# A change to a kernel

A Trainium2 kernel in raw Bass. Each change is traced through the code before it is run; then its result is given, and at the end why.

## The inputs

From the reference program:

~~~python
kernel_name = 'mk_xattn_ffn_d2_seqx_r8_f35d84'
~~~

The reference program's inputs, by name, type and shape:

~~~text
x: float32 [32, 128, 128]
ctx_1024: float32 [32, 77, 128]
L0_xattn_Wq: float32 [128, 128]
L0_xattn_bq: float32 [128]
L0_xattn_Wk: float32 [128, 128]
L0_xattn_bk: float32 [128]
L0_xattn_Wv: float32 [128, 128]
L0_xattn_bv: float32 [128]
L0_xattn_Wo: float32 [128, 128]
L0_xattn_bo: float32 [128]
L0_ffn_Wg: float32 [128, 16]
L0_ffn_w1: float32 [16, 128, 512]
L0_ffn_w2: float32 [16, 512, 128]
L1_ffn_W_up: float32 [512, 128]
L1_ffn_W_down: float32 [128, 512]
L1_ffn_W_q: float32 [512, 128]
L1_ffn_keys: float32 [4, 64, 2, 64]
L1_ffn_down_embed: float32 [512, 128]
L1_ffn_up_embed: float32 [512, 128]
~~~

## The kernel

This version passes the check below. Parts that the changes do not touch are left out, as marked.

~~~python
from contextlib import ExitStack
import numpy as np
import concourse.bass as bass
from concourse import mybir
F32 = mybir.dt.float32
BF16 = mybir.dt.bfloat16
U32 = mybir.dt.uint32
ALU = mybir.AluOpType
ACT = mybir.ActivationFunctionType
AXX = mybir.AxisListType.X
P = 128
D = 128
NT = 32
BT = 4
TT = 2 * BT
NB = NT // BT
NI = NB // 2
TK = 77
HEADS_A = 16
DH = D // HEADS_A
KJ = TK // HEADS_A
KA = KJ * HEADS_A
NE = 16
CAP = NT * P // NE
F = 512
FC = F // P
NBUF = 4
HP = 4
NK = 64
TOP = 8
PE_N = 512
XI = PE_N // NK
LATE = 4
SUMS = TOP + (TOP - 1) * LATE
DENSE = XI * NK
WIDE = DENSE + SUMS
ROOM = WIDE + SUMS
HD = 1
LAST_HEADS = (1, 2, 3, 0)
EPS = 1e-5
MASKED = -1e30
DUMP = NT * P
class Steps:
    def __init__(self, eng, sem):
        self.eng, self.sem, self.n = eng, sem, 0
    def turn(self):
        self.eng.sem_clear(self.sem)
        self.n = 0
    def mark(self, ins):
        ins.then_inc(self.sem, 1)
        self.n += 1
        return self.n
    def need(self, n):
        self.eng.wait_ge(self.sem, n)
    def __call__(self, ins):
        self.need(self.mark(ins))
def program(nc, a):
    with ExitStack() as ctx:
        def sb(name, shape, dt=F32):
# ... lines 60 to 66 stand in the diff
        ctx_t = sb("ctx_t", [P, NT, TK])
        ident = sb("ident", [P, P])
        head_mask = sb("head_mask", [P, KA])
        before = sb("before", [P, P], BF16)
        ones_bf = sb("ones_bf", [P, P], BF16)
        causal = sb("causal", [P, TK])
        expert_less = sb("expert_less", [P, NE])
        centre = sb("centre", [P, P])
        dump_row = sb("dump_row", [P, NT])
        minus_half = sb("minus_half", [P, TT])
        eps1 = sb("eps1", [P, 1])
        eps_d = sb("eps_d", [P, 1])
        arena = sb("arena", [P, 4, HP * ROOM])
        vv = [arena[:, p, :].rearrange("p (h w) -> p h w", h=HP) for p in two]
        pp = [arena[:, 2 + p, 0:HP * WIDE].rearrange("p (h w) -> p h w", h=HP) for p in two]
        zeros = arena[:, 2, 0:1024]
        he = [arena[:, 0, p * FC * CAP:(p + 1) * FC * CAP].rearrange("p (c s) -> p c s", c=FC) for p in two]
        xe = [arena[:, 1, b * CAP:(b + 1) * CAP].rearrange("p (s d) -> p s d", s=2) for b in range(NBUF)]
        xe_t = [arena[:, 1, (NBUF + p) * CAP:(NBUF + p + 1) * CAP] for p in two]
        ye = [arena[:, 1, (NBUF + 2 + p) * CAP:(NBUF + 3 + p) * CAP].rearrange("p (s d) -> p s d", s=2) for p in two]
        xh_t = [arena[:, 3, p * BT * P:(p + 1) * BT * P].rearrange("p (b t) -> p b t", b=BT) for p in two]
        wq = sb("wq", [P, D])
        wk_t = sb("wk_t", [P, D])
        wv_t = sb("wv_t", [P, D])
        wo_t = sb("wo_t", [P, D])
        bq = sb("bq", [P, 1])
        bk = sb("bk", [P, 1])
        bv = sb("bv", [P, 1])
        bo_rows = sb("bo_rows", [KA, D])
        wg = sb("wg", [P, NE])
        wg_c = sb("wg_c", [P, NE])
        bq_rows = sb("bq_rows", [P, P])
        w_up_t = sb("w_up_t", [P, F])
        w_down_t = sb("w_down_t", [P, FC, D])
        down_t = sb("down_t", [P, PE_N])
        up_e = sb("up_e", [P, FC, D])
        wq1 = sb("wq1", [P, HP, D])
        keys1 = sb("keys1", [P, HP, NK])
        z1 = sb("z1", [P, 2 * HP * NK])
        gate = sb("gate", [P, NT])
        gather_row = sb("gather_row", [P, NT])
        bn = sb("bn", [P, TT, 6])
        bn2 = sb("bn2", [P, TT, 6])
        mv, mv2 = sb("mv", [P, TT, 2]), sb("mv2", [P, TT, 2])
        ve, rstd, nb, ve2, rstd2, nb2 = (sb(n, [P, TT]) for n in "ve rstd nb ve2 rstd2 nb2".split())
        xn = [sb(f"xn{p}", [P, BT, D]) for p in two]
        xn_t = [sb(f"xn_t{p}", [P, BT, P]) for p in two]
        km = [sb(f"km{p}", [P, BT, KA]) for p in two]
        vm = [sb(f"vm{p}", [P, BT, KA]) for p in two]
        gk = [sb(f"gk{p}", [P, BT, KA]) for p in two]
        uv = [sb(f"uv{p}", [KA, BT, D]) for p in two]
        smax = [sb(f"smax{p}", [P, BT * HEADS_A]) for p in two]
        ssum = [sb(f"ssum{p}", [P, BT * HEADS_A]) for p in two]
        attn = [sb(f"attn{p}", [P, BT, KA]) for p in two]
        attn_t = [sb(f"attn_t{p}", [KA, BT, P]) for p in two]
        xh = [sb(f"xh{p}", [P, BT, D]) for p in two]
# ... lines 123 to 136 left out
        w2 = [sb(f"w2_{b}", [P, FC, D]) for b in range(NBUF)]
        made_row = sb("made_row", [P, NT], U32)
        yg = [sb(f"yg{p}", [P, BT, D]) for p in two]
        rows_of = [xh, yg]
        sc = [sb(f"sc{p}", [P, BT, TK]) for p in two]
        cmax = [sb(f"cmax{p}", [P, BT]) for p in two]
        csum = [sb(f"csum{p}", [P, BT]) for p in two]
        cbias, cscale, cve2, cve3, crstd, cnb = ([sb(f"{n}{p}", [P, BT]) for p in two] for n in "cbias cscale cve2 cve3 crstd cnb".split())
        cbn2, cbn3 = ([sb(f"{n}{p}", [P, BT, 6]) for p in two] for n in "cbn2 cbn3".split())
        cmv2, cmv3 = ([sb(f"{n}{p}", [P, BT, 2]) for p in two] for n in "cmv2 cmv3".split())
        p_t = [sb(f"p_t{p}", [TK, BT, P]) for p in two]
        x3_t = sb("x3_t", [P, NT, P])
        first = [sb(f"first{p}", [P, HP, 3 * TOP]) for p in two]
        sim_y = [sb(f"sim_y{p}", [P, HP - 1, NK]) for p in two]
        picked_all = sb("picked", [P, 2, HP * WIDE])
        picked = [picked_all[:, p, :].rearrange("p (h w) -> p h w", h=HP) for p in two]
        made_x = picked_all[:, :, :].rearrange("p o w -> p (o w)")[:, 0:NT * D].rearrange("p (n d) -> p n d", n=NT)
        xt = [sb(f"xt{p}", [P, P]) for p in two]
        h1 = [sb(f"h1{p}", [P, FC, P]) for p in two]
        near = [sb(f"near{p}", [P, HP, 3 * TOP]) for p in two]
        best = [sb(f"best{p}", [P, HP, TOP]) for p in two]
        bexp = [sb(f"bexp{p}", [P, HP, TOP]) for p in two]
        bsum = [sb(f"bsum{p}", [P, HP]) for p in two]
        w_t = [sb(f"w_t{p}", [P, FC, P]) for p in two]
        wts_kv, wts_a, wts_d, wts_z, ctx_in = map(sem, "wts_kv wts_a wts_d wts_z ctx_in".split())
        held, cleared = sem("held"), sem("cleared")
        consts, pool_steps, dve_steps, act_steps = sem("consts"), sem("pool_steps"), sem("dve_steps"), sem("act_steps")
        x_in = [sem(f"x_in{p}") for p in two]
        zeroed = sem("zeroed")
        z_mm, z_ready = sem("z_mm"), sem("z_ready")
        (stat1_ready, rstd1_ready, stat2_ready, rstd2_ready, xn_ready, xnt_mm, xnt_ready, kv_mm, km_ready, vm_ready, g_mm, g_ready, u_mm, u_ready,
         sc_mm, shift_ready, exp_ready, attn_ready, at_mm, at_ready, o_mm, x1_ready, xh_ready, xht_mm, xht_ready,
         lg_mm, lshift_ready, lexp_ready, oh_ready, carry_ready, loc_mm, loc_read, loc_ready, rows_ready, wg_mm, wg_ready) = map(sem, (
            "stat1_ready rstd1_ready stat2_ready rstd2_ready xn_ready xnt_mm xnt_ready kv_mm km_ready vm_ready g_mm g_ready u_mm u_ready "
            "sc_mm shift_ready exp_ready attn_ready at_mm at_ready o_mm x1_ready xh_ready xht_mm xht_ready "
            "lg_mm lshift_ready lexp_ready oh_ready carry_ready loc_mm loc_read loc_ready rows_ready wg_mm wg_ready").split())
        scattered = [[sem(f"scattered{n}{p}") for p in two] for n in two]
        w_in = [sem(f"w_in{b}") for b in range(NBUF)]
        xe_in = [sem(f"xe_in{b}") for b in range(NBUF)]
        xet_mm, xet_ready, h_mm, h_lo, h_hi, y_mm, y_ready = map(sem, "xet_mm xet_ready h_mm h_lo h_hi y_mm y_ready".split())
        y_out = [sem(f"y_out{p}") for p in two]
        made_row_ready = sem("made_row_ready")
        gathered = [sem(f"gathered{n}") for n in range(NB)]
        cc_mm, cc_ready = sem("cc_mm"), sem("cc_ready")
        (x2_ready, cstat2_ready, crstd2_ready, cstat3_ready, crstd3_ready, cxnt_mm, cxnt_ready, csc_mm, cmax_ready, cbias_ready, cexp_ready, cpt_mm,
         cpt_ready, co_mm, x3_ready, croot3_ready) = map(sem, (
            "x2_ready cstat2_ready crstd2_ready cstat3_ready crstd3_ready cxnt_mm cxnt_ready csc_mm cmax_ready cbias_ready cexp_ready cpt_mm "
            "cpt_ready co_mm x3_ready croot3_ready").split())
        (down_mm, xt3_mm, xt3_ready, cxh_ready, sim_mm, sim_ready, score_mm, up_mm, h1_ready, near_ready, vv_ready,
         best_ready, own_ready, bexp_ready, norm_ready, pp_ready, picked_ready, weighed, silu_ready, tail_ready, wt_mm,
         out_mm, x4_ready) = map(sem, (
            "down_mm xt3_mm xt3_ready cxh_ready sim_mm sim_ready score_mm up_mm h1_ready near_ready vv_ready "
            "best_ready own_ready bexp_ready norm_ready pp_ready picked_ready weighed silu_ready tail_ready wt_mm "
            "out_mm x4_ready").split())
        xt_in = [sem(f"xt_in{p}") for p in two]
# ... lines 192 to 197 stand in the diff
            return sims(p)[:, 0][:, :, TOP]
        stored = [sem(f"stored{p}") for p in two]
        ctx_row = ctx_t[:, :, :].rearrange("p n k -> p (n k)")
        pieces = [(lo, min(lo + 512, NT * TK)) for lo in range(0, NT * TK, 512)]
        block = ctx.enter_context(nc.Block())
        FIRST = 0
        def load_expert(eng, e, b):
            eng.dma_start(w1[b][:, :], a["w1"][bass.ds(e, 1), :, :].rearrange("o m f -> m (o f)")).then_inc(w_in[b], 16)
            eng.dma_start(w2[b][:, :, :], a["w2"][bass.ds(e, 1), :, :].rearrange("o (c f) m -> f (o c) m", c=FC)
                          ).then_inc(w_in[b], 16)
        x_rows = a["x"].rearrange("b t d -> t b d")
        out_rows = a["out"].rearrange("b t d -> t b d")
        def begin(eng, sems, by=1):
            for s in sems:
                eng.sem_inc(s, by)
        def hold(eng, s, value):
            eng.wait_ge(s, value)
            eng.sem_inc(held, 1)
        @block.sync
        def _(sp):
            begin(sp, (*x_in, *xe_in, *y_out, *xt_in), 16)
            def load_blocks(i):
                for p in two:
                    sp.wait_ge(x_in[p], 16 + 32 * i)
                    sp.dma_start(x_all[:, bass.ds(i * TT + p * BT, BT), :],
                                 x_rows[:, bass.ds(i * TT + p * BT, BT), :]).then_inc(x_in[p], 16)
                    sp.dma_start(ctx_t[:, bass.ds(i * TT + p * BT, BT), :],
                                 a["ctx_t"][:, bass.ds(i * TT + p * BT, BT), :]).then_inc(x_in[p], 16)
            load_blocks(0)
            load_blocks(1)
            sp.dma_start(wq1[:, :, :], a["w_q"].rearrange("(c q) d -> q c d", q=P)).then_inc(wts_z, 16)
            sp.dma_start(keys1[:, :, :], a["keys"]).then_inc(wts_z, 16)
            for b in range(NBUF):
                load_expert(sp, b, b)
            sp.dma_start(ctx_nat[:, :, :], a["ctx"].rearrange("b k d -> k b d")).then_inc(ctx_in, 16)
            for t, src in ((w_up_t[:, :], a["w_up_t"]), (w_down_t[:, :, :], a["w_down_t"].rearrange("(c i) d -> i c d", c=FC)),
                           (down_t[:, :], a["down_t"]), (up_e[:, :, :], a["up_e"].rearrange("(c i) d -> i c d", c=FC))):
                sp.dma_start(t, src).then_inc(wts_d, 16)
            with sp.Fori(2, NI) as i:
                load_blocks(i)
            for n in two:
                for p in two:
                    sp.wait_ge(scattered[n][p], 16 * BT * (NI // 2))
            def load_slots(i, b):
                sp.wait_ge(xe_in[b], 16 + 16 * i)
                sp.dma_start(xe[b][:, :, :],
                             a["slots"][bass.ds(i * NBUF * CAP + b * CAP, CAP), :].rearrange("(s p) d -> p s d", p=P)
                             ).then_inc(xe_in[b], 16)
            def experts(i, more):
                for b in range(NBUF):
                    if more:
                        sp.wait_ge(xet_mm, 1 + NBUF * i + b + 1)
                        load_slots(i + 1, b)
# ... lines 251 to 253 left out
                    if more:
# ... lines 255 to 260 left out
            def load_d(i):
                for p in two:
                    sp.wait_ge(up_mm, 1 + 2 * i)
                    sp.wait_ge(xt_in[p], 16 + 16 * i)
                    sp.dma_start(xt[p][:, :], x3_t[:, bass.ds(i * 2 + p, 1), :].rearrange("d o t -> d (o t)")
                                 ).then_inc(xt_in[p], 16)
            def store_d(i):
                for p in two:
                    sp.wait_ge(x4_ready, 1 + 2 * i + p + 1)
# ... lines 270 to 283 left out
        def _(pool):
# ... lines 285 to 290 left out
            step(pool.affine_select(out=hm, in_=hm, compare_op=ALU.is_ge, fill=0.0, base=0,
                                    pattern=[[0, KJ], [-DH, HEADS_A]], channel_multiplier=1))
            step(pool.affine_select(out=hm, in_=hm, compare_op=ALU.is_ge, fill=0.0, base=DH - 1,
# ... lines 294 to 296 left out
            step(pool.memset(eps_d[:, :], EPS * D))
            step(pool.tensor_scalar(centre[:, :], ident[:, :], -1.0 / D, None, ALU.add))
            pool.nop().then_inc(consts, 1)
            step(pool.memset(before[:, :], 1.0))
            step(pool.affine_select(out=before[:, :], in_=before[:, :], compare_op=ALU.is_ge, fill=0.0, base=-1,
# ... lines 302 to 304 left out
            step(pool.affine_select(out=causal[:, :], in_=causal[:, :], compare_op=ALU.is_ge, fill=MASKED, base=0,
# ... lines 306 to 310 left out
            def roots1(i):
# ... lines 312 to 314 left out
                step(pool.tensor_scalar(ve[:, :], mv[:, :, 1], EPS, None, ALU.add))
                step(pool.tensor_tensor(rstd[:, :], ve[:, :], minus_half[:, :], ALU.pow))
                step(pool.tensor_tensor(nb[:, :], mv[:, :, 0], rstd[:, :], ALU.mult))
                pool.tensor_scalar(nb[:, :], nb[:, :], -1.0, None, ALU.mult).then_inc(rstd1_ready, 1)
            def roots2(i):
# ... lines 320 to 322 left out
                step(pool.tensor_scalar(ve2[:, :], mv2[:, :, 1], EPS, None, ALU.add))
                step(pool.tensor_tensor(rstd2[:, :], ve2[:, :], minus_half[:, :], ALU.pow))
                step(pool.tensor_tensor(nb2[:, :], mv2[:, :, 0], rstd2[:, :], ALU.mult))
                pool.tensor_scalar(nb2[:, :], nb2[:, :], -1.0, None, ALU.mult).then_inc(rstd2_ready, 1)
            def counts(i):
                pool.wait_ge(oh_ready, i + 1)
                step(pool.tensor_tensor(oh_sums[:, :, :], onehot[:, 0:BT, :], onehot[:, BT:TT, :], ALU.add))
                step(pool.tensor_tensor(oh_sums[:, 0:2, :], oh_sums[:, 0:2, :], oh_sums[:, 2:4, :], ALU.add))
                step(pool.tensor_tensor(oh_sums[:, 0, :], oh_sums[:, 0, :], oh_sums[:, 1, :], ALU.add))
                pool.wait_ge(loc_mm, i + 1)
                pool.tensor_tensor(carry[:, :], carry[:, :], oh_sums[:, 0, :], ALU.add).then_inc(carry_ready, 1)
            def rows(i):
# ... lines 335 to 338 left out
                step(pool.tensor_scalar(row_f[:, :], e_less[:, :], float(CAP), float(NE * CAP), ALU.mult, ALU.add))
                step(pool.tensor_tensor(gather_row[:, tiles], row_f[:, :], loc[:, :], ALU.add))
                step(pool.tensor_tensor(row_f[:, :], gather_row[:, tiles], dump_row[:, tiles], ALU.subtract))
                step(pool.tensor_tensor(row_f[:, :], row_f[:, :], valid[:, :], ALU.mult))
                step(pool.tensor_tensor(row_f[:, :], row_f[:, :], dump_row[:, tiles], ALU.add))
# ... lines 344 to 376 left out
            def biases3(g):
# ... lines 378 to 381 left out
                step(pool.tensor_tensor(cnb[p][:, :], cmv3[p][:, :, 0], crstd[p][:, :], ALU.mult))
                pool.tensor_scalar(cnb[p][:, :], cnb[p][:, :], -1.0, None, ALU.mult).then_inc(crstd3_ready, 1)
# ... lines 384 to 394 left out
            def sums(i, p):
                pool.wait_ge(near_ready, 2 * i + p + 1)
                pool.tensor_tensor(vv[p][:, 0:HP - 1, 0:DENSE].rearrange("p h (i j) -> p h i j", i=XI),
                                   near[p][:, 0:HP - 1, TOP:2 * TOP].unsqueeze(3).broadcast_to([P, HP - 1, XI, NK]),
                                   sim_y[p][:, :, :].unsqueeze(2).broadcast_to([P, HP - 1, XI, NK]),
                                   ALU.add).then_inc(vv_ready, 1)
            def weigh(i, p):
                pool.wait_ge(pp_ready, 2 * i + p + 1)
                pool.wait_ge(picked_ready, 1 + 2 * i + p + 1)
                pool.tensor_tensor(pp[p][:, :, :], pp[p][:, :, :], picked[p][:, :, :], ALU.mult).then_inc(weighed, 1)
# ... lines 405 to 413 left out
            pool.wait_ge(picked_ready, 1 + NT)
            for h in LAST_HEADS:
                pool.tensor_tensor(pp[1][:, h, :], pp[1][:, h, :], picked[1][:, h, :], ALU.mult).then_inc(weighed, 1)
        @block.scalar
        def _(act):
# ... lines 419 to 423 left out
            for t, src in ((wq[:, :], a["wq"]), (wo_t[:, :], a["wo_t"]), (bq[:, :], a["bq"].rearrange("(e o) -> e o", o=1)),
                           (wg[:, :], a["wg"]),
                           (bo_rows[:, :], a["bo"].rearrange("(o e) -> o e", o=1).broadcast_to([KA, D]))):
# ... lines 427 to 429 left out
            def normalise(first, dst, scale, bias, done):
                for t in range(BT):
                    ins = act.activation(dst[:, t, :], x_all[:, first + t, :], ACT.Identity,
# ... lines 433 to 470 left out
            def turn(i, j, more):
                exps(i, 0)
                if j is not None:
# ... lines 474 to 478 left out
                if more:
# ... lines 480 to 482 left out
                if j is not None:
                    choice_exps(j)
                if more:
# ... lines 486 to 489 left out
                if more:
# ... lines 491 to 501 left out
            for n, (lo, hi) in enumerate(pieces):
                act.wait_ge(cc_mm, n + 1)
                copy(cc_ready, ctx_row[:, lo:hi], bank[(0, 2, 3, 4, 6)[n]][:, 0:hi - lo])
# ... lines 505 to 526 left out
            def roots2(g):
                p = g % 2
                act.wait_ge(cstat2_ready, g + 1)
                step(act.activation(cve2[p][:, :], cmv2[p][:, :, 1], ACT.Ln, bias=eps_d[:, 0:1], scale=float(D)))
# ... lines 531 to 586 left out
            def similarities(i, p):
                act.wait_ge(sim_mm, 2 * i + p + 1)
                if i is not FIRST:
                    act.wait_ge(vv_ready, 2 * i - 2 + p + 1)
                act.activation(first[p][:, :, TOP:2 * TOP], sims(p)[:, 0, :, NK - XI:NK], ACT.Copy)
                copy(sim_ready, sim_y[p][:, :, :], sims(p)[:, 1, 0:HP - 1])
            def hidden(i, p):
                act.wait_ge(up_mm, 1 + 2 * i + p + 1)
                act.activation(h1[p][:, :, :], bank[4 * p][:, :].rearrange("p (c t) -> p c t", c=FC), ACT.Silu
                               ).then_inc(h1_ready, 1)
            def best_exps(i):
                for p in two:
                    act.wait_ge(best_ready, 1 + 2 * i + p + 1)
                    act.activation(bexp[p][:, :, :], best[p][:, :, :], ACT.Exp).then_inc(bexp_ready, 1)
            def exps(i, p):
                act.wait_ge(best_ready, 1 + 2 * i + p + 1)
                if i is not FIRST:
# ... lines 604 to 606 left out
                act.activation(pp[p][:, :, :], vv[p][:, :, 0:WIDE], ACT.Exp).then_inc(pp_ready, 1)
# ... lines 608 to 613 left out
            def weights_out(i, p):
                act.wait_ge(wt_mm, 2 * i + p + 1)
                copy(wt_ready[p], w_t[p][:, :, :], bank[4 * p][:, :].rearrange("p (c t) -> p c t", c=FC))
            def turn(i, j, more):
                if j is not None:
# ... lines 619 to 621 left out
                if j is not None:
                    weights_out(j, 0)
                    weights_out(j, 1)
                if more:
# ... lines 626 to 630 left out
                if more:
# ... lines 632 to 651 left out
        def _(pe):
# ... lines 653 to 669 left out
            def values(i, p):
                pe.wait_ge(g_ready, 2 * i + p + 1)
                for t in range(BT):
                    ins = pe.matmul(bank[p][0:KA, t * D:(t + 1) * D], vm[p][:, t, :], wo_t[:, :], start=True, stop=True)
# ... lines 674 to 681 left out
            def scores(i, p):
# ... lines 683 to 698 left out
            def attention(i, p):
                pe.wait_ge(at_ready, 2 * i + p + 1)
                pe.wait_ge(u_ready, 2 * i + p + 1)
                for t in range(BT):
                    ins = pe.matmul(bank[4 + p][:, t * D:(t + 1) * D], attn_t[p][:, t, :], uv[p][:, t, :], start=True, stop=True)
# ... lines 704 to 720 left out
            def places(i):
# ... lines 722 to 724 left out
                for t in range(TT - 1):
                    left = TT - 1 - t
                    pe.matmul(o[:, (t + 1) * NE:].rearrange("p (b e) -> p b e", b=left), ones_bf[:, :],
                              onehot[:, t:t + 1, :].broadcast_to([P, left, NE]), start=False, stop=False)
                if i:
                    pe.wait_ge(carry_ready, i)
                pe.matmul(o.rearrange("p (b e) -> p b e", b=TT), ones_bf[:, :],
                          carry[:, :].unsqueeze(1).broadcast_to([P, TT, NE]), start=False, stop=True).then_inc(loc_mm, 1)
# ... lines 733 to 742 left out
            def turn(i, j, more):
                scores(i, 0)
                if j is not None:
                    places(j)
                values(i, 0)
                scores(i, 1)
# ... lines 749 to 751 left out
                if more:
# ... lines 753 to 755 left out
                if more:
                    keys_values(i + 1, 1)
                attention(i, 1)
                if more:
# ... lines 760 to 762 left out
                if more:
# ... lines 764 to 766 left out
                if more:
# ... lines 768 to 774 left out
            for s in two:
                for h in range(HP):
                    c, lo = s * 2 + h // 2, (h % 2) * NK
                    ins = pe.matmul(bank[1 + 4 * (h % 2)][:, c * NK:(c + 1) * NK], wq1[lo:lo + NK, c, :],
                                    keys1[lo:lo + NK, c, :], start=True, stop=True, skip_group_check=True)
                    ins.then_inc(z_mm, 1)
            for n, (lo, hi) in enumerate(pieces):
                pe.matmul(bank[(0, 2, 3, 4, 6)[n]][:, 0:hi - lo], centre[:, :], ctx_row[:, lo:hi],
# ... lines 783 to 786 left out
            with pe.Fori(0, NE // NBUF) as i:
# ... lines 788 to 793 left out
                def hidden(b):
                    pe.wait_ge(w_in[b], 32 * i + 32)
                    pe.wait_ge(xet_ready, 1 + NBUF * i + b + 1)
                    for c in range(FC):
# ... lines 798 to 800 left out
                def make(b):
# ... lines 802 to 804 left out
                    for s in two:
                        for c in range(FC):
                            ins = pe.matmul(bank[6 + b % 2][:, s * D:(s + 1) * D], he[b % 2][:, c, s * P:(s + 1) * P],
                                            w2[b][:, c, :], start=c == 0, stop=c == FC - 1)
# ... lines 809 to 830 left out
            def scores(g):
# ... lines 832 to 836 left out
                    ins = pe.matmul(bank[4 * p + 1][:, t * TK:(t + 1) * TK], xn_t[p][:, t, :], ctx_t[:, g * BT + t, :],
                                    start=True, stop=True)
                ins.then_inc(csc_mm, 1)
            def probabilities_t(g):
                p = g % 2
                pe.wait_ge(cexp_ready, g + 1)
                if g >= 2:
                    pe.wait_ge(cpt_ready, g - 1)
                for t in range(BT):
                    ins = pe.transpose(bank[4 * p + 2][0:TK, t * P:(t + 1) * P], sc[p][:, t, :], ident[:, :])
                ins.then_inc(cpt_mm, 1)
            def attention(g):
                p = g % 2
                pe.wait_ge(cpt_ready, g + 1)
                if g >= 2:
                    pe.wait_ge(xt3_ready, g - 1)
                for t in range(BT):
                    ins = pe.matmul(bank[4 * p + 3][:, t * D:(t + 1) * D], p_t[p][:, t, :], ctx_nat[:, g * BT + t, :],
                                    start=True, stop=True)
                ins.then_inc(co_mm, 1)
            def last_tokens_t(g):
                p = g % 2
                pe.wait_ge(x3_ready, g + 1)
                pe.wait_ge(cxh_ready, g + 1)
                for t in range(BT):
                    ins = pe.transpose(bank[4 * p + 3][:, t * P:(t + 1) * P], xh[p][:, t, :], ident[:, :])
                ins.then_inc(xt3_mm, 1)
            tokens_t(0)
            scores(0)
            tokens_t(1)
            probabilities_t(0)
            scores(1)
            for g in range(NB - 1):
                attention(g)
                if g:
                    last_tokens_t(g - 1)
                if g + 2 < NB:
                    tokens_t(g + 2)
                probabilities_t(g + 1)
                if g + 2 < NB:
                    scores(g + 2)
            attention(NB - 1)
            last_tokens_t(NB - 2)
            pe.wait_ge(wts_d, 64)
            def keys(i):
                for p in two:
                    pe.wait_ge(xt_in[p], 32 + 16 * i)
                    pe.wait_ge(best_ready, 1 + 2 * i - 2 + p + 1 if i is not FIRST else 1)
                    pe.matmul(bank[4 * p + 1][:, :], xt[p][:, :], z1[:, :], start=True, stop=True).then_inc(sim_mm, 1)
            def up(i, p):
                pe.wait_ge(h1_ready, 1 + 2 * i - 2 + p + 1 if i is not FIRST else 1)
                for c in range(FC):
                    ins = pe.matmul(bank[4 * p][:, c * P:(c + 1) * P], w_up_t[:, c * P:(c + 1) * P], xt[p][:, :],
                                    start=True, stop=True)
# ... lines 891 to 902 stand in the diff
                    pe.wait_ge(h1_ready, 1 + 2 * j + 2 + p + 1)
                for c in range(FC):
                    for h in range(HP):
                        n = P - 1 if c == FC - 1 and h > 0 else P
# ... lines 907 to 916 stand in the diff
                    back(j, 0)
                    back(j, 1)
                if more:
                    keys(i + 1)
                if j is not None:
                    add_experts(j, 0)
                    add_experts(j, 1)
                for p in two:
# ... lines 925 to 930 stand in the diff
            for p in two:
                scores(FIRST, p)
            for p in two:
# ... lines 934 to 939 stand in the diff
            turn(NT // 2 - 1, NT // 2 - 2, False)
            back(NT // 2 - 1, 0, more=False)
            pe.wait_ge(cleared, 1)
            for n, h in enumerate(LAST_HEADS):
                pe.wait_ge(silu_ready, NT + n)
                for c in range(FC):
                    if h == 0 and c == FC - 1:
                        pe.wait_ge(tail_ready, NT)
                    rows = P - 1 if c == FC - 1 and h > 0 else P
                    ins = pe.matmul(bank[4][0:rows, c * P:(c + 1) * P], pp[1][:, h, c * P:c * P + rows], ident[:, :],
# ... lines 950 to 956 stand in the diff
            step = Steps(dve, dve_steps)
            def own_tile(i, p, t):
                return x_all[:, i * TT + p * BT + t, :]
            def own_statistics(i, p, bn, mv, done):
                for t in range(BT):
                    ins = dve.bn_stats(bn[:, p * BT + t, :], own_tile(i, p, t))
                step(ins)
                for t in range(BT):
                    ins = dve.bn_aggr(mv[:, p * BT + t, :], bn[:, p * BT + t, :])
                ins.then_inc(done, 1)
            def statistics1(i, p):
                if i:
                    dve.wait_ge(rstd1_ready, i)
                hold(dve, x_in[p], 16 + 32 * i + 32)
                own_statistics(i, p, bn, mv, stat1_ready)
            def keys_values(i, p):
                dve.wait_ge(kv_mm, 2 * i + p + 1)
                if i:
                    dve.wait_ge(sc_mm, 2 * (i - 1) + p + 1)
                    dve.wait_ge(u_mm, 2 * (i - 1) + p + 1)
                kv = bank[p][:, :].rearrange("p (v b k) -> p v b k", v=2, b=BT)
                for v, (dst, bias, done) in enumerate(((km, bk, km_ready), (vm, bv, vm_ready))):
                    dve.scalar_tensor_tensor(out=dst[p][:, :, :], in0=kv[:, v], scalar=bias[:, 0:1],
                                             in1=head_mask[:, :].unsqueeze(1).broadcast_to([P, BT, KA]),
                                             op0=ALU.add, op1=ALU.mult).then_inc(done, 1)
            def values(i, p):
                dve.wait_ge(u_mm, 2 * i + p + 1)
                if i:
                    dve.wait_ge(o_mm, 2 * (i - 1) + p + 1)
                dve.scalar_tensor_tensor(out=uv[p][:, :, :], in0=bo_rows[:, :].unsqueeze(1).broadcast_to([KA, BT, D]),
                                         scalar=1.0 / HEADS_A,
                                         in1=bank[p][0:KA, :].rearrange("p (b d) -> p b d", b=BT),
                                         op0=ALU.mult, op1=ALU.add).then_inc(u_ready, 1)
            def shift(i, p):
                dve.wait_ge(sc_mm, 2 * i + p + 1)
                if i:
                    dve.wait_ge(at_mm, 2 * (i - 1) + p + 1)
                s = bank[2 + p][:, 0:BT * KA].rearrange("p (b j h) -> p b j h", b=BT, j=KJ)
                m = smax[p][:, :].rearrange("p (b h) -> p b h", b=BT)
                step(dve.tensor_reduce(m, s.rearrange("p b j h -> p b h j"), AXX, ALU.max))
                dve.tensor_tensor(attn[p][:, :, :].rearrange("p b (j h) -> p b j h", j=KJ), s,
                                  m.unsqueeze(2).broadcast_to([P, BT, KJ, HEADS_A]), ALU.subtract).then_inc(shift_ready, 1)
            def divide(i, p):
                dve.wait_ge(exp_ready, 2 * i + p + 1)
                s = attn[p][:, :, :].rearrange("p b (j h) -> p b j h", j=KJ)
                m = ssum[p][:, :].rearrange("p (b h) -> p b h", b=BT)
                step(dve.tensor_reduce(m, s.rearrange("p b j h -> p b h j"), AXX, ALU.add))
                step(dve.reciprocal(ssum[p][:, :], ssum[p][:, :]))
                dve.tensor_tensor(s, s, m.unsqueeze(2).broadcast_to([P, BT, KJ, HEADS_A]), ALU.mult).then_inc(attn_ready, 1)
            def add_attention(i, p):
                blk = x_all[:, i * TT + p * BT:i * TT + p * BT + BT, :]
                dve.wait_ge(o_mm, 2 * i + p + 1)
                dve.tensor_tensor(blk, blk, bank[4 + p][:, :].rearrange("p (b d) -> p b d", b=BT), ALU.add).then_inc(x1_ready, 1)
# ... lines 1010 to 1014 left out
            def choices(i):
                lg = bank[7][:, 0:TT * NE].rearrange("p (b e) -> p b e", b=TT)
                numbers = expert_less[:, :].unsqueeze(1).broadcast_to([P, TT, NE])
# ... lines 1018 to 1022 left out
                step(dve.tensor_tensor(logit[:, :, :], lg, lmax[:, :].unsqueeze(2).broadcast_to([P, TT, NE]), ALU.subtract))
                step(dve.scalar_tensor_tensor(out=place[:, :, :], in0=logit[:, :, :], scalar=0.0, in1=numbers,
                                              op0=ALU.is_ge, op1=ALU.mult))
                step(dve.tensor_reduce(e_less[:, :], place[:, :, :], AXX, ALU.min))
                dve.tensor_tensor(onehot[:, :, :], numbers, e_less[:, :].unsqueeze(2).broadcast_to([P, TT, NE]),
                                  ALU.is_equal).then_inc(oh_ready, 1)
            def choice_shift(i):
# ... lines 1030 to 1032 left out
                dve.tensor_tensor(lexp[:, :, :], logit[:, :, :], rstd2[:, :].unsqueeze(2).broadcast_to([P, TT, NE]),
                                  ALU.mult).then_inc(lshift_ready, 1)
            def locations(i):
# ... lines 1036 to 1039 left out
                dve.tensor_tensor(place[:, :, :], onehot[:, :, :],
                                  bank[7][:, 256:256 + TT * NE].rearrange("p (b e) -> p b e", b=TT),
                                  ALU.mult).then_inc(loc_read, 1)
                dve.wait_ge(loc_read, i + 1)
                dve.tensor_reduce(loc[:, :], place[:, :, :], AXX, ALU.add).then_inc(loc_ready, 1)
            def gates(i):
                dve.wait_ge(lexp_ready, i + 1)
                step(dve.tensor_reduce(lsum[:, :], lexp[:, :, :], AXX, ALU.add))
                step(dve.reciprocal(lsum[:, :], lsum[:, :]))
                dve.wait_ge(rows_ready, i + 1)
                step(dve.tensor_tensor(gate[:, i * TT:i * TT + TT], lsum[:, :], valid[:, :], ALU.mult))
            def turn(i, j, more):
                shift(i, 0)
                if j is not None:
# ... lines 1054 to 1057 left out
                if more:
# ... lines 1059 to 1063 left out
                if more:
                    keys_values(i + 1, 0)
                add_attention(i, 1)
                if more:
# ... lines 1068 to 1071 left out
                if j is not None:
# ... lines 1073 to 1081 left out
            dve.tensor_copy(bq_rows[:, :], bq[:, :].broadcast_to([P, P])).then_inc(wg_ready, 1)
# ... lines 1083 to 1118 left out
            def combine(g):
                dve.wait_ge(gathered[g], 16 * BT)
                for n in range(g * BT, g * BT + BT):
                    ins = dve.scalar_tensor_tensor(out=tile(n), in0=made_x[:, n, :], scalar=gate[:, n:n + 1],
                                                   in1=tile(n), op0=ALU.mult, op1=ALU.add)
# ... lines 1124 to 1142 left out
            def maximum(g):
# ... lines 1144 to 1147 left out
                step(dve.tensor_tensor(sc[p][:, :, :], bank[4 * p + 1][:, 0:BT * TK].rearrange("p (b k) -> p b k", b=BT),
                                       causal[:, :].unsqueeze(1).broadcast_to([P, BT, TK]), ALU.add))
                dve.tensor_reduce(cmax[p][:, :], sc[p][:, :, :], AXX, ALU.max, negate=True).then_inc(cmax_ready, 1)
            def biases(g):
# ... lines 1152 to 1154 left out
                dve.tensor_tensor(cbias[p][:, :], cmax[p][:, :], cscale[p][:, :], ALU.mult).then_inc(cbias_ready, 1)
# ... lines 1156 to 1159 left out
            def add_attention(g):
                p = g % 2
                dve.wait_ge(co_mm, g + 1)
                for t in range(BT):
                    n = g * BT + t
                    ins = dve.scalar_tensor_tensor(out=tile(n), in0=bank[4 * p + 3][:, t * D:(t + 1) * D],
                                                   scalar=csum[p][:, t:t + 1], in1=tile(n), op0=ALU.mult, op1=ALU.add)
# ... lines 1167 to 1169 left out
            statistics2(0)
            maximum(0)
            biases(0)
            combine(1)
            statistics2(1)
            shares(0)
            maximum(1)
            biases(1)
            for g in range(2, NB):
                combine(g)
                add_attention(g - 2)
                statistics3(g - 2)
                statistics2(g)
                shares(g - 1)
                maximum(g)
                biases(g)
            add_attention(NB - 2)
            statistics3(NB - 2)
            shares(NB - 1)
            add_attention(NB - 1)
            statistics3(NB - 1)
            def near_tops(i, p):
                hold(dve, sim_ready, 2 * i + p + 1)
                for h in range(HP):
                    ins = dve.max(first[p][:, h, 0:TOP], sims(p)[:, 0, h, 0:NK - XI])
                step(ins)
                for h in range(HP):
                    ins = dve.max(top_y(p)[:, h, :], sims(p)[:, 1, h, :])
                for h in range(HP):
                    ins = dve.max(first[p][:, h, 2 * TOP:3 * TOP], first[p][:, h, 0:2 * TOP])
                step(ins)
                step(dve.tensor_tensor(most(p), first[p][:, :, 2 * TOP], top_y(p)[:, :, 0], ALU.add))
                dve.tensor_tensor(near[p][:, :, :], first[p][:, :, :], most(p).unsqueeze(2).broadcast_to([P, HP, 3 * TOP]),
                                  ALU.subtract).then_inc(near_ready, 1)
            def own_sums(i, p):
                dve.wait_ge(near_ready, 2 * i + p + 1)
                dve.tensor_tensor(vv[p][:, HP - 1, 0:DENSE].rearrange("p (i j) -> p i j", i=XI),
                                  near[p][:, HP - 1, TOP:2 * TOP].unsqueeze(2).broadcast_to([P, XI, NK]),
                                  sims(p)[:, 1, HP - 1, :].unsqueeze(1).broadcast_to([P, XI, NK]),
                                  ALU.add).then_inc(own_ready, 1)
            def best_pairs(i, p):
                dve.wait_ge(near_ready, 2 * i + p + 1)
                top = top_y(p)
                dst = vv[p][:, :, DENSE:ROOM].rearrange("p h (s w) -> p h s w", s=2)
                firsts = near[p][:, :, :].rearrange("p h (s k) -> p h s k", s=3)[:, :, 0:3:2]
                dve.tensor_tensor(dst[:, :, :, 0:TOP], firsts[:, :, :, 0:1].broadcast_to([P, HP, 2, TOP]),
                                  top.unsqueeze(2).broadcast_to([P, HP, 2, TOP]), ALU.add)
                for s in two:
                    ins = dve.tensor_tensor(dst[:, :, s, TOP:SUMS].rearrange("p h (r c) -> p h r c", c=LATE),
                                            firsts[:, :, s, 1:TOP].unsqueeze(3).broadcast_to([P, HP, TOP - 1, LATE]),
                                            top[:, :, 0:LATE].unsqueeze(2).broadcast_to([P, HP, TOP - 1, LATE]), ALU.add)
                step(ins)
                for h in range(HP):
# ... lines 1223 to 1238 stand in the diff
                step(dve.tensor_reduce(bsum[p][:, :], bexp[p][:, :, :], AXX, ALU.add))
                dve.reciprocal(bsum[p][:, :], bsum[p][:, :]).then_inc(norm_ready, 1)
            def tail(j, p, last=None):
                dve.wait_ge(silu_ready, 2 * j + p + 1 if last is None else NT + HP - 1)
                dve.tensor_reduce(pp[p][:, 0, PE_N - 1:PE_N], pp[p][:, :, PE_N - 1:WIDE], mybir.AxisListType.XY, ALU.add
                                  ).then_inc(tail_ready, 1)
# ... lines 1245 to 1251 stand in the diff
                if j is not None:
                    tail(j, 1)
                pick(i, 0)
                norms(i, 0)
                pick(i, 1)
                if j is not None:
                    result(j, 0)
                norms(i, 1)
                if j is not None:
                    result(j, 1)
                if more:
                    near_tops(i + 1, 0)
                    own_sums(i + 1, 0)
                    best_pairs(i + 1, 0)
                tail(i, 0)
                if more:
                    near_tops(i + 1, 1)
                    own_sums(i + 1, 1)
            step.turn()
            near_tops(0, 0)
            own_sums(0, 0)
            best_pairs(0, 0)
            near_tops(0, 1)
            own_sums(0, 1)
            turn(0, None, True)
            with dve.Fori(1, NT // 2 - 1) as i:
                turn(i, i - 1, True)
            turn(NT // 2 - 1, NT // 2 - 2, False)
            dve.wait_ge(h1_ready, 1 + NT)
            dve.memset(bank[4][:, :], 0.0).then_inc(cleared, 1)
            tail(NT // 2 - 1, 1, last=True)
            result(NT // 2 - 1, 0)
            result(NT // 2 - 1, 1)
def kernel(**inputs):
    from concourse import bacc
    from concourse.bass_utils import run_bass_kernel_spmd
    i = {name: np.asarray(value) for name, value in inputs.items()}
    keys = i["L1_ffn_keys"].transpose(2, 0, 3, 1)
    keys = keys.reshape(2, HP // 2, 2 * NK, NK).reshape(HP, P, NK).transpose(1, 0, 2)
    arrays = {
        "x": i["x"], "ctx": i["ctx_1024"], "ctx_t": i["ctx_1024"].transpose(2, 0, 1),
        "wq": i["L0_xattn_Wq"], "wk_t": i["L0_xattn_Wk"].T, "wv_t": i["L0_xattn_Wv"].T, "wo_t": i["L0_xattn_Wo"].T,
        "bq": i["L0_xattn_bq"], "bk": i["L0_xattn_bk"], "bv": i["L0_xattn_bv"], "bo": i["L0_xattn_bo"],
        "wg": i["L0_ffn_Wg"], "w1": i["L0_ffn_w1"], "w2": i["L0_ffn_w2"],
        "w_up_t": i["L1_ffn_W_up"].T, "w_down_t": i["L1_ffn_W_down"].T, "w_q": i["L1_ffn_W_q"], "keys": keys,
        "down_t": i["L1_ffn_down_embed"].T, "up_e": i["L1_ffn_up_embed"],
    }
    arrays = {name: np.ascontiguousarray(value) for name, value in arrays.items()}
    nc = bacc.Bacc("TRN2", target_bir_lowering=False, num_devices=1)
    args = {name: nc.dram_tensor(name, value.shape, F32, kind="ExternalInput").ap() for name, value in arrays.items()}
    args["out"] = nc.dram_tensor("out", (NT, P, D), F32, kind="ExternalOutput").ap()
    args["slots"] = nc.dram_tensor("slots", (DUMP + NT * P, D), F32, kind="Internal").ap()
    args["made"] = nc.dram_tensor("made", (NE * CAP, D), F32, kind="Internal").ap()
    program(nc, args)
    return run_bass_kernel_spmd(nc, [arrays], core_ids=[0]).results[0]["out"]
~~~

## The check

Each version is built for the chip and then run in the instruction-level simulator with its race detector on. The run must end, and the outputs must be finite and agree with the reference within bounds. A version can fail by a data race, a semaphore race, a deadlock, NaN or inf, wrong values, a read of memory that it has not written, or a refusal by the build. The simulator fills memory that was never written with NaN and refuses most reads of bytes that still belong to an earlier tile.

## Change 1, to the kernel above

~~~diff
--- before.py
+++ after.py
@@ -60,7 +60,8 @@
             return ctx.enter_context(nc.sbuf_tensor(f"{name}_sb", shape, dt))
         def sem(name):
             return ctx.enter_context(nc.semaphore(name))
-        bank = [ctx.enter_context(nc.psum_tensor(f"bank{n}", [P, 512], F32)) for n in range(8)]
+        banks = ctx.enter_context(nc.psum_tensor("banks", [P, 8 * 512], F32))
+        bank = [banks[:, n * 512:(n + 1) * 512] for n in range(8)]
         two = range(2)
         x_all = sb("x_all", [P, NT, D])
         ctx_nat = sb("ctx_nat", [TK, NT, D])
@@ -192,6 +193,10 @@
         wt_ready = [sem(f"wt_ready{p}") for p in two]
         def sims(p):
             return bank[4 * p + 1][:, :].rearrange("p (s h k) -> p s h k", s=2, h=HP)
+        def scores_of(p):
+            return banks[:, (4 * p + 2) * 512:(4 * p + 2) * 512 + WIDE]
+        def results(p):
+            return bank[4 * p + 3][:, P:P + D]
         def top_y(p):
             return sims(p)[:, 0][:, :, 0:TOP]
         def most(p):
@@ -891,12 +896,18 @@
                 ins.then_inc(up_mm, 1)
             def scores(i, p):
                 pe.wait_ge(picked_ready, 1 + 2 * i - 2 + p + 1 if i is not FIRST else 1)
-                pe.matmul(bank[4 * p + 2][:, :], xt[p][:, :], down_t[:, :], start=True, stop=True).then_inc(score_mm, 1)
+                pe.matmul(bank[4 * p + 2][:, :], xt[p][:, :], down_t[:, :], start=True, stop=True)
+            def last_scores(p):
+                pe.matmul(bank[4 * p + 3][:, 0:SUMS], xt[p][:, :], down_t[:, PE_N - 1:PE_N].broadcast_to([P, SUMS]),
+                          start=True, stop=True).then_inc(score_mm, 1)
             def down(i, p):
                 pe.wait_ge(h1_ready, 1 + 2 * i + p + 1)
-                pe.wait_ge(x4_ready, 1 + 2 * i - 2 + p + 1 if i is not FIRST else 1)
+                if i is not FIRST:
+                    pe.wait_ge(x4_ready, 1 + 2 * i - 2 + p + 1)
+                else:
+                    pe.wait_ge(picked_ready, 1 + p + 1)
                 for c in range(FC):
-                    pe.matmul(bank[4 * p + 3][:, 0:D], h1[p][:, c, :], w_down_t[:, c, :], start=c == 0, stop=False)
+                    pe.matmul(results(p), h1[p][:, c, :], w_down_t[:, c, :], start=c == 0, stop=False)
             def back(j, p, more=True):
                 pe.wait_ge(tail_ready, 2 * j + p + 1)
                 if more:
@@ -907,10 +918,12 @@
                         ins = pe.matmul(bank[4 * p][0:n, c * P:(c + 1) * P], pp[p][:, h, c * P:c * P + n], ident[:, :],
                                         is_transpose=True, start=h == 0, stop=h == HP - 1)
                 ins.then_inc(wt_mm, 1)
-            def add_experts(j, p):
+            def add_experts(j, p, more=True):
                 pe.wait_ge(wt_ready[p], 1 + j + 1)
+                if more:
+                    pe.wait_ge(picked_ready, 1 + 2 * j + 2 + p + 1)
                 for c in range(FC):
-                    ins = pe.matmul(bank[4 * p + 3][:, 0:D], w_t[p][:, c, :], up_e[:, c, :], start=False, stop=c == FC - 1)
+                    ins = pe.matmul(results(p), w_t[p][:, c, :], up_e[:, c, :], start=False, stop=c == FC - 1)
                 ins.then_inc(out_mm, 1)
             def turn(i, j, more):
                 if j is not None:
@@ -925,6 +938,7 @@
                     down(i, p)
                     if more:
                         scores(i + 1, p)
+                        last_scores(p)
                         up(i + 1, p)
             pe.wait_ge(cmax_ready, NB)
             keys(FIRST)
@@ -934,6 +948,8 @@
                 up(FIRST, p)
             last_tokens_t(NB - 1)
             pe.wait_ge(xt3_ready, NB)
+            for p in two:
+                last_scores(p)
             turn(FIRST, None, True)
             with pe.Fori(1, NT // 2 - 1) as i:
                 turn(i, i - 1, True)
@@ -950,7 +966,7 @@
                                     is_transpose=True, start=False, stop=n == HP - 1, skip_group_check=True)
             ins.then_inc(wt_mm, 1)
             for p in two:
-                add_experts(NT // 2 - 1, p)
+                add_experts(NT // 2 - 1, p, more=False)
         @block.vector
         def _(dve):
             begin(dve, (y_ready, x4_ready, best_ready, picked_ready))
@@ -1223,16 +1239,14 @@
                     ins = dve.max(best[p][:, h, :], vv[p][:, h, WIDE:ROOM])
                 ins.then_inc(best_ready, 1)
             def pick(i, p):
-                got = bank[4 * p + 2]
                 dve.wait_ge(best_ready, 1 + 2 * i + p + 1)
                 dve.wait_ge(vv_ready, 2 * i + p + 1)
                 dve.wait_ge(own_ready, 2 * i + p + 1)
                 dve.wait_ge(score_mm, 2 * i + p + 1)
-                for lo, hi, scores in ((DENSE, WIDE, got[:, PE_N - 1:PE_N].broadcast_to([P, SUMS])), (0, DENSE, got[:, :])):
-                    for h in range(HP):
-                        ins = dve.scalar_tensor_tensor(out=picked[p][:, h, lo:hi], in0=vv[p][:, h, lo:hi],
-                                                       scalar=best[p][:, h, TOP - 1:TOP], in1=scores,
-                                                       op0=ALU.is_ge, op1=ALU.mult)
+                for h in range(HP):
+                    ins = dve.scalar_tensor_tensor(out=picked[p][:, h, :], in0=vv[p][:, h, 0:WIDE],
+                                                   scalar=best[p][:, h, TOP - 1:TOP], in1=scores_of(p),
+                                                   op0=ALU.is_ge, op1=ALU.mult)
                 ins.then_inc(picked_ready, 1)
             def norms(i, p):
                 dve.wait_ge(bexp_ready, 2 * i + p + 1)
@@ -1245,7 +1259,7 @@
             def result(j, p):
                 dve.wait_ge(out_mm, 2 * j + p + 1)
                 xs = x_all[:, bass.ds(2 * j + p, 1), :].rearrange("p o d -> p (o d)")
-                dve.tensor_tensor(xs, xs, bank[4 * p + 3][:, 0:D], ALU.add).then_inc(x4_ready, 1)
+                dve.tensor_tensor(xs, xs, results(p), ALU.add).then_inc(x4_ready, 1)
             def turn(i, j, more):
                 step.turn()
                 best_pairs(i, 1)
~~~

### Trace

1. The diff, hunk by hunk.
 - `banks` becomes one PSUM tensor [P, 4096], and `bank[n]` are its 512-column views.
 - `scores_of(p)` is 548 columns from bank 4p+2. `results(p)` is columns 128:256 of bank 4p+3.
 - `scores` loses its increment. `last_scores(p)` writes 36 columns of bank 4p+3 and increments `score_mm`.
 - `down` gets a different FIRST wait and a new destination.
 - `add_experts` gets a `picked_ready` wait and a new destination.
 - `turn` and the prologue call `last_scores`. The epilogue passes `more=False`.
 - `pick` becomes one instruction per head over 548 columns.
 - `result` reads `results(p)`.

2. Shapes. SUMS = 8 + 7·4 = 36, DENSE = 8·64 = 512, WIDE = 548, ROOM = 584. The PSUM tensor takes 4096·4 = 16 KiB per partition, the same eight banks. For p = 0, `scores_of` is columns 1024:1572, which is bank 2 whole and bank 3 columns 0:36. For p = 1 it is 3072:3620, bank 6 whole and bank 7 columns 0:36. `picked[p][:, h, :]`, `vv[p][:, h, 0:WIDE]` and `scores_of(p)` are each 548 wide. One operand is in PSUM and the other tensor is in SBUF. The Trainium skill's page on engine details says that one instruction may read several PSUM banks. Each matmul still stays inside one bank: 512 columns, 36 columns, or 128:256. Legal.

3. Do the 36 columns hold the right value? `down_t[:, PE_N - 1:PE_N].broadcast_to([P, SUMS])` repeats expert column 511, so every output equals the score of column 511. The removed code broadcast `got[:, PE_N - 1:PE_N]`, the same number. The values match.

4. Is the first read covered? `scores(FIRST, p)` writes banks 2 and 6. `last_scores(0)` and `last_scores(1)` follow `pe.wait_ge(xt3_ready, NB)`. `pick(0, 0)` waits `score_mm >= 1` and `pick(0, 1)` waits for 2. The increments come from `last_scores`, later on the same queue than `scores`, and matmuls complete in program order according to the skill. Both regions are written before the read. Banks 3 and 7 previously held `last_tokens_t` output, and `xt3_ready >= NB` means that all of it was copied out.

5. Can a PE write to bank 4p+3 meet the wider `pick` read?
 - At i = 0, `down(0, p)` waits `picked_ready >= 2 + p`, which with the initial 1 is `pick(0, p)` complete.
 - At i = 5, `add_experts(4, p)` waits 1 + 8 + 2 + p + 1 = 12 + p, and `pick(5, p)` raises it to 1 + 10 + p + 1 = 12 + p. `down(5, p)` follows on that queue. `last_scores(p)` for i = 6 follows `scores(6, p)`, which waits 12 + p.
 - In the last turn, `add_experts(14, p)` waits 32 + p, reached by `pick(15, p)`.
 - The closing `add_experts(15, p, more=False)` comes after those waits.
 
 No bank conflict appears with `pick`.

6. Can `result` meet a write? `result(j, p)` follows `out_mm`. The next write to bank 4p+3 is `down(j + 1, p)`, which waits `x4_ready >= 1 + 2j + p + 1`, exactly that result. Closed.

7. Does the new wait form a cycle? `add_experts(4, 0)` needs `pick(5, 0)`, and `add_experts(4, 1)` needs `pick(5, 1)`. On the Vector queue both precede `result(4, 0)`, and the score matmuls for trip 5 were issued in the previous turn. `norms(5, 0)`, between the picks, needs `bexp_ready` from `best_exps`, whose place in the ScalarE turn is left out. The unchanged `down(5, 0)` wait on `result(4, 0)` already demanded `pick(5, 1)` at nearly the same point in the PE queue. The printed lines show no cycle.

8. Semaphore counts: one `score_mm` per pair, as before, two per trip. `picked_ready` increments once per pick, on the last head. VectorE is strict FIFO, and earlier heads are writes by the same in-order engine, as in the pattern of the removed loop. Nothing is added to a clear.

9. Next question: bank 4p+3 now hosts two accumulation groups. What order do they run in? `down(i, p)` issues four matmuls into `results(p)` with `start=c == 0, stop=False`, so the group stays open. It is closed by `add_experts(i, p)` with `start=False` in the following turn. Between them, the `turn` loop runs `scores(i + 1, p)`, then `last_scores(p)`, a matmul with `start=True` into columns 0:36 of that same bank.

10. What does that start do to columns 128:256? The skill's PSUM page states that a matmul with `first_mm` clears the `has_written` bits of the whole 2 KiB bank on the quadrants it writes, not just its own columns, and leaves the data. `last_scores` has 128 output partitions (`xt[p]` is [P, P]), so all four quadrants are cleared. Afterwards only columns 0:36 carry set bits. Disjoint columns do not protect the open group.

11. By hand for p = 0:
 - `down(0, 0)` c = 0 overwrites columns 128:256 of bank 3 and sets bits. c = 1..3 add. The columns hold the dense FFN result for tile 0.
 - `last_scores(0)` for trip 1 clears those bits.
 - In turn 1, `add_experts(0, 0)` c = 0 has `start=False`, finds the bits clear and overwrites, so the dense result is lost. c = 1..3 add the rest of the expert term.
 - `result(0, 0)` adds only the expert term to `x_all`.
 
 The same happens for p = 1 in bank 7, and at i = 5 and i = 14, since `more` is True through turn 14.

12. Last trip: turn 15 has `more=False`, so no `last_scores` follows `down(15, p)`. Tiles 30 and 31 stay right, and tiles 0 to 29 lose `h1 @ w_down_t`. Could an intervening line restore the bits? Between the two, PE writes `up` and `back` into bank 4p and `keys` into bank 4p+1, none in 4p+3. Nothing restores them.

13. Reverse direction: `down` with `start=True` clears bits of columns 0:36, but those scores are complete and already picked. Harmless.

14. Weighing: the lost sum is certain on every schedule, because one PE queue orders it, and no race or NaN accompanies it. The numbers remain finite. The skill says the chip raises no error for it. A group check is hinted at by `skip_group_check=True` elsewhere, but its rule is not shown, so a refusal is only a lesser possibility. The forecast is that 30 of 32 tiles come out without the second layer's dense FFN term, beyond the bounds.

Verdict before the run: it gives wrong values (chance of passing: 4 in 100).

### Result

The version failed with a data race.

~~~text
RaceCondition: Single-core race (core 0)
READ(xt0_sb) without proper synchronization with prior op WRITE(xt0_sb) that updates xt_in0 to 48, but this READ only waited on xt_in0 >= 32. The prior op is SDMA packets on HWDGE queue of SP (qSPDynamicHW) engines 0,1,2,3,4,5,6,7,8,9,10,11,12,13,14,15 (#89 on engine 0).
Prior Instruction I-292 :  SP DMACopy wait:S[xt_in0]>=32 out=[dt.float32@xt0_sb_set:[[128, 128], [1, 128]]] in=[dt.float32@x3_t_sb_set+256:[[4096, 128], [1, 128]]] queue=qSPDynamicHW mode=Copy oob_is_err=True cce_op=AluOpType.bypass single_packet=False ant_dge_precooked=False  update:S[xt_in0]+=16
Current Instruction I-2402 :  PE Matmult wait:S[xt3_ready]>=8 out=[dt.float32@banks_set+1536:[[4096, 128], [1, 36]]] in=[dt.float32@down_t_sb_set+511:[[512, 128], [0, 36]], dt.float32@xt0_sb_set:[[128, 128], [1, 128]]] start_tensor_calc=True stop_tensor_calc=True tile_size=(128, 128) tile_position=(0, 0)  update:S[score_mm]++1
~~~

## Trying a fix

The write of `xt0_sb` (I-292) waits `xt_in0 >= 32` and raises it to 48: it is `load_d(1)`. The read (I-2402, columns from 1536, 36 wide) is the prologue's `last_scores(0)`, covered only by the 32 of `keys(FIRST)`. `load_d(1)` waits `up_mm >= 3`, which both `up(FIRST, p)` reach before the added prologue calls, so nothing holds the load back. SP must also wait for `score_mm >= 2 * i`. Moving `up(FIRST, p)` later could block ScalarE lines left out. Steps 9 to 11 name a second fault: `last_scores` clears the bits of the open `results(p)` group. It has to run before `down`'s matmuls, and `score_mm` should rise after them, because `pick` reads that bank.

~~~diff
--- before.py
+++ after.py
@@ -267,4 +267,6 @@
                 for p in two:
                     sp.wait_ge(up_mm, 1 + 2 * i)
+                    if i is not FIRST:
+                        sp.wait_ge(score_mm, 2 * i)
                     sp.wait_ge(xt_in[p], 16 + 16 * i)
                     sp.dma_start(xt[p][:, :], x3_t[:, bass.ds(i * 2 + p, 1), :].rearrange("d o t -> d (o t)")
@@ -897,9 +899,9 @@
             def scores(i, p):
                 pe.wait_ge(picked_ready, 1 + 2 * i - 2 + p + 1 if i is not FIRST else 1)
-                pe.matmul(bank[4 * p + 2][:, :], xt[p][:, :], down_t[:, :], start=True, stop=True)
+                return pe.matmul(bank[4 * p + 2][:, :], xt[p][:, :], down_t[:, :], start=True, stop=True)
             def last_scores(p):
-                pe.matmul(bank[4 * p + 3][:, 0:SUMS], xt[p][:, :], down_t[:, PE_N - 1:PE_N].broadcast_to([P, SUMS]),
-                          start=True, stop=True).then_inc(score_mm, 1)
-            def down(i, p):
+                return pe.matmul(bank[4 * p + 3][:, 0:SUMS], xt[p][:, :], down_t[:, PE_N - 1:PE_N].broadcast_to([P, SUMS]),
+                                 start=True, stop=True)
+            def down(i, p, more):
                 pe.wait_ge(h1_ready, 1 + 2 * i + p + 1)
                 if i is not FIRST:
@@ -907,4 +909,6 @@
                 else:
                     pe.wait_ge(picked_ready, 1 + p + 1)
+                if more:
+                    last_scores(p)
                 for c in range(FC):
                     pe.matmul(results(p), h1[p][:, c, :], w_down_t[:, c, :], start=c == 0, stop=False)
@@ -936,8 +940,7 @@
                     add_experts(j, 1)
                 for p in two:
-                    down(i, p)
+                    down(i, p, more)
                     if more:
-                        scores(i + 1, p)
-                        last_scores(p)
+                        scores(i + 1, p).then_inc(score_mm, 1)
                         up(i + 1, p)
             pe.wait_ge(cmax_ready, NB)
@@ -950,5 +953,5 @@
             pe.wait_ge(xt3_ready, NB)
             for p in two:
-                last_scores(p)
+                last_scores(p).then_inc(score_mm, 1)
             turn(FIRST, None, True)
             with pe.Fori(1, NT // 2 - 1) as i:
~~~

SP reloads `xt` for pair i only after 2i counts of `score_mm`, so both prologue reads are done. In a turn, `last_scores` follows the waits on `pick(i, p)` and `result(i - 1, p)`, with no group open; `down` then keeps its bits until `add_experts`. `score_mm` still rises twice per trip, now after `down`. Remaining risks are a cycle through ScalarE lines left out and a refusal of the new wait on SP; both look small. Chance of passing: 83 in 100.

The patched version passed the check.

The pass confirms the two mends together: neither was tested alone, and the patched version was not run on a chip. The patch cures both faults and gives up only that `load_d(1)` can overlap the closing token transposes. "It has to run before `down`'s matmuls" is too strong: by the skill's rule, `start=False` after `down` also keeps the open group. "SP must also wait" is too strong as well: any order that puts both prologue reads before the refill will do, and from `load_d(2)` on `up_mm` already covers the new reads, so the added wait matters for `load_d(1)` alone. The fear of blocking ScalarE rests on left-out lines.

## Why change 1 failed

The kernel's own handshake in `load_d` decides: `up_mm` stands for the end of PE's reads of `xt`. Before the change `xt` had no reader after `up`, so it held. A chip could be harmed too: while PE stalls on `x3_ready` or `xt3_ready`, the refill may land, and the 36 columns would hold scores of tile 2 instead of tile 0. No chip run shows it.

The trace in hindsight. Step 4 tested only the PSUM output and `score_mm`. It never asked who may overwrite the operand `xt[p]`; step 1 did not list `xt` as a buffer with a new late reader, and step 8 left `up_mm` uncounted. The printed `load_d` and the prologue order showed the fault. Step 14's "no race or NaN accompanies it" is therefore false. Step 3's "The values match" supposes that `scores` and `last_scores` read the same `xt[p]`; for the first pair nothing in change 1 ensures that.

Steps 9 to 12 name a second fault, which the skill's PSUM page supports. No run shows it, since the first run stopped at the race. The patched version does not have it: `last_scores` runs before the group in `results(p)` opens, and nothing else starts in that bank before `add_experts` closes it.

To carry over. When a change adds a late read of a DMA-filled buffer, find the semaphores that the refill waits for and check, in the prologue as well as the loop, that at least one of the awaited increments comes after the new read has completed. If none does, move the read or, as the patch does, add a wait. Checking the destination and the result count does not cover the operand.
